# A change to a kernel

A Trainium2 kernel in raw Bass. Each change is traced through the code before it is run; then its result is given, and at the end why.

## The inputs

The reference program's inputs, by name, type and shape:

~~~text
x: float32 [2, 128, 256]
ctx_1024: float32 [2, 2048, 128]
mask_BxS2_bf1: bool [2, 2048]
L0_xattn_Wq: float32 [256, 2048]
L0_xattn_Wk: float32 [128, 1024]
L0_xattn_Wv: float32 [128, 1024]
L0_xattn_Wo: float32 [2048, 256]
L0_attn_w_qkv: float32 [256, 768]
L0_attn_w_out: float32 [256, 256]
L0_attn_q_gain: float32 [16]
L0_ffn_router_weight: float32 [8, 256]
L0_ffn_router_bias: float32 [8]
L0_ffn_gate_up_proj: float32 [8, 256, 512]
L0_ffn_gate_up_proj_bias: float32 [8, 512]
L0_ffn_down_proj: float32 [8, 256, 256]
L0_ffn_down_proj_bias: float32 [8, 256]
~~~

## The kernel

This version passes the check below. Parts that the changes do not touch are left out, as marked.

~~~python
import concourse.bass as bass
from concourse import mybir
from contextlib import ExitStack
import math
def perceiver_block(nc, x, ctx, ctxT, mask, Wq, WkT, WvT, Wo, w_qkv, w_out, q_gain, router_wT_, router_b,
                    gate_up, gate_up_biasT, down, down_bias, rope, out):
    f32, i32, f32r, bf16, u8 = mybir.dt.float32, mybir.dt.int32, mybir.dt.float32r, mybir.dt.bfloat16, mybir.dt.uint8
    ALU, ACT, AX = mybir.AluOpType, mybir.ActivationFunctionType, mybir.AxisListType
    P = 128
    B, T, D = x.shape
    DV, KEYS = ctxT.shape[0], ctxT.shape[2]
    DC = D // P
    H = Wo.shape[1]
    G = WkT.shape[1]
    KB = KEYS // P
    PAIRS = B * G
    SH = 16
    SD = D // SH
    E, TWO_I = gate_up.shape[0], gate_up.shape[2]
    IC = TWO_I // 2 // P
    SCALE = 1.0 / math.sqrt(P)
    MASKED = 2.0 ** 100
    CAUSAL = -3.0e38
    LN_EPS, UNIT_EPS = 1e-5, 1e-6
    ROOT_BITS = float(0x5F3759DF)
    ALPHA, LIMIT = 1.702, 7.0
    es = ExitStack()
    with es:
        at = {"next": (nc.sbuf_base + 63) // 64 * 64}
        def size(dt):
            return {f32: 4, f32r: 4, bf16: 2, u8: 1}[dt]
        def sb(name, shape, dt, over=None):
            n = size(dt)
# ... lines 34 to 39 left out
            else:
                offset = over["next"]
                over["next"] += n
                assert over["next"] <= over["end"], name
            return nc.alloc_sbuf_tensor_at(name, shape, dt, offset=offset)
        def region(nbytes):
            start = at["next"]
            at["next"] += nbytes
            return lambda skip=0: {"next": start + skip, "end": start + nbytes}
        def sem(name):
            return es.enter_context(nc.semaphore(name))
        ident = sb("ident", [P, P], f32)
        xt = sb("xt", [P, B, D], f32)
        wp_hi = sb("wp_hi", [P, H, D], f32r)
# ... lines 54 to 116 left out
        mask_u8 = sb("mask_u8", [P, B, KEYS], u8, o)
        h0 = sb("h0", [P, B, D], f32, o)
        hT0 = sb("hT0", [P, DC, B * T], f32, o)
        wp_lo = sb("wp_lo", [P, H, D], f32r, r_late())
        EA, DA = 3, 2
# ... lines 122 to 136 left out
        def per_row(name, shape, dt, piece, skip):
            out_ = []
            for b in range(B):
                o = r_ctx((2 * piece + b) * part + skip)
                out_.append(sb(f"{name}{b}", [P] + shape, dt, o))
                assert o["next"] <= r_ctx()["next"] + (2 * piece + b + 1) * part, name
            return out_
        qkz = per_row("qkz", [3, D], f32, 0, 0)
        qkT = per_row("qkT", [6, P], f32, 0, 3072)
# ... lines 146 to 166 left out
        norm_s = per_row("norm_s", [4, 2 * SH], f32, 1, 6144)
        stat_s = per_row("stat_s", [4, SH], f32, 1, 1280)
        lg = per_row("lg", [E], f32, 1, 1024)
        top = per_row("top", [8], f32, 1, 1056)
        gap = per_row("gap", [4], f32, 1, 1088)
        rank = per_row("rank", [E], f32, 1, 1120)
        pick = per_row("pick", [2, E], f32, 1, 1152)
        gates = per_row("gates", [2, E], f32, 1, 1216)
        assert at["next"] <= nc.sbuf_usable_end, at
        ps = es.enter_context(nc.psum_tensor("ps", [P, 8 * 512], f32))
        def bank(k, n=512):
            return ps[:, 512 * k:512 * k + n]
        x_in, wk_in, mask_in = sem("x_in"), [sem(f"wk_in{n}") for n in range(2)], sem("mask_in")
        ctx_in = [sem(f"ctx_in{n}") for n in range(4)]
        wq_in = [sem(f"wq_in{i}") for i in range(4)]
        wv_in, wo_in, small_in = sem("wv_in"), sem("wo_in"), sem("small_in")
        attn_w_in, down_b_in, out_stored = sem("attn_w_in"), sem("down_b_in"), sem("out_stored")
        gu_in, down_in = [sem(f"gu_in{e}") for e in range(E)], [sem(f"down_in{e}") for e in range(E)]
        ident_ready, consts_ready, pool_set = sem("ident_ready"), sem("consts_ready"), sem("pool_set")
        ln_stat, ln_aggr, ln_var, ln_rstd, ln_out = sem("ln_stat"), sem("ln_aggr"), sem("ln_var"), sem("ln_rstd"), sem("ln_out")
        prep_pe, prep_act, prep_dve, hT_copied = sem("prep_pe"), sem("prep_act"), sem("prep_dve"), sem("hT_copied")
        ctx_rounded, ctx_split = sem("ctx_rounded"), sem("ctx_split")
        mask_ready, acc_clear, attend_ready = sem("mask_ready"), sem("acc_clear"), sem("attend_ready")
        q_hi_ready, q_split_ready = sem("q_hi_ready"), sem("q_split_ready")
        scores_ready, scores_drained, nb_ready, exps = sem("scores_ready"), sem("scores_drained"), sem("nb_ready"), sem("exps")
        pT_ready, hi_ready, lo_ready = sem("pT_ready"), sem("hi_ready"), sem("lo_ready")
        u_ready, u_hi_ready, u_lo_ready, proj_ready, proj_added = sem("u_ready"), sem("u_hi_ready"), sem("u_lo_ready"), sem("proj_ready"), sem("proj_added")
        wprime_pe, wprime_hi, wprime_lo = sem("wprime_pe"), sem("wprime_hi"), sem("wprime_lo")
        sums_ready, inv_ready = sem("sums_ready"), sem("inv_ready")
        prep = [("hT", 0), ("q", 0), ("q", 1), ("qp", 0), ("q", 2), ("qp", 1), ("q", 3), ("qp", 2), ("q", 4), ("qp", 3),
                ("q", 5), ("qp", 4), ("q", 6), ("qp", 5), ("q", 7), ("qp", 6), ("qp", 7)]
        def engines_of(task):
            kind, n = task
            return {"hT": ("hT",), "q": ("act",), "qp": ("dve",)}[kind]
        def ctx_part(j):
            b, n = j // 8, j % 4
            if j // 4 % 2 == 0:
                keys = slice(n * 512, (n + 1) * 512)
                return ctxT_s[:, b, keys], ctxT_hi[:, b, keys], ctxT_lo[:, b, keys]
            blocks = slice(b * KB + 4 * n, b * KB + 4 * n + 4)
            return tuple(w[:, blocks, :].rearrange("p k c -> p (k c)") for w in (ctx_s, ctx_hi, ctx_lo))
        def evacuated(task):
            e = engines_of(task)[-1]
            if e == "hT":
                return hT_copied, 1
            upto = prep[:prep.index(task) + 1]
            return (prep_act if e == "act" else prep_dve), sum(e in engines_of(t) for t in upto)
        n_act = sum("act" in engines_of(t) for t in prep)
        n_dve = sum("dve" in engines_of(t) for t in prep)
        WPRIME_AT = (0, 1, 2, 3, 4, 5, 8, 9)
        def pair_loop(eng, body):
            body(0, 0)
            body(1, 1)
            with eng.Fori(1, G // 2) as two:
                body(two * 2, 2)
                body(two * 2 + 1, 3)
            for m in range(G, PAIRS + 2):
                body(m, m)
        def wait_above(eng, s, value, at_value):
            if at_value > 0:
                eng.wait_ge(s, value)
        def live(p):
            return 0 <= p < PAIRS
        def norm_count(n, b):
            return b if n == 0 else B + 2 * b + n - 1
        def norm_stats(dve, n, b, src):
            k = norm_count(n, b)
            dve.bn_stats(ln_st[:, n, b, :], src).then_inc(ln_stat, 1)
            dve.wait_ge(ln_stat, k + 1)
            dve.bn_aggr(ln_mv[:, n, b, :], ln_st[:, n, b, :]).then_inc(ln_aggr, 1)
            dve.wait_ge(ln_aggr, k + 1)
            dve.tensor_scalar(ln_ve[:, n, b:b + 1], ln_mv[:, n, b, 1:2], LN_EPS, None, ALU.add).then_inc(ln_var, 1)
        def norm_root(pool, n, b):
            k = norm_count(n, b)
            pool.wait_ge(ln_var, k + 1)
            pool.tensor_tensor(ln_rs[:, n, b:b + 1], ln_ve[:, n, b:b + 1], minus_half[:, 0:1], ALU.pow).then_inc(ln_rstd, 1)
        def norm_apply(dve, n, b, src, dst):
            k = norm_count(n, b)
            dve.wait_ge(ln_rstd, k + 1)
            dve.tensor_scalar(dst, src, ln_mv[:, n, b, 0:1], ln_rs[:, n, b:b + 1], ALU.subtract, ALU.mult).then_inc(ln_out, 1)
        s_ = {name: sem(name) for name in (
            "qk_copied", "rotated", "even_ready", "root_y", "norm_gain", "qkz_clear", "qk_final", "qk_pe",
            "squares", "v_pe", "v_ready", "self_nb", "self_exp", "self_pT", "self_y", "pT_copied",
            "yT_ready", "gap", "gap_exp", "gu_pe", "up_clip", "gate_min", "glu", "tanh_ready", "res_added",
            "root_u", "att_sum", "x1_ready", "norm_a", "norm_sums", "self_scores", "self_max", "att_inv",
            "x1_half", "self_inv", "self_sum", "inv_spread", "inv_turned", "inv_copied",
            "norm_pool", "self_proj", "x2_ready", "router_ready", "lg", "top", "cmp", "before", "above",
            "ranked", "gap_one", "second", "gap_inv", "both", "gates_ready", "gatesT", "gatesT_copied",
            "bias_ready", "res_init", "gate_raw", "act_ready", "up_raw", "down_ready", "hT1_pe",
            "hT1_ready", "qkTa_ready", "qkTb_ready", "hT2_pe", "hT2_ready", "qkTa_pe", "qkTb_pe",)}.__getitem__
        A_BANK, B_BANK = 2, 3
        S_BANK = [(2, 3, 2, 3), (2, 3, 4, 5)]
        T_BANK = [(2, 2, 2, 2), (2, 4, 5, 2)]
        R_BANK = 4
        S_SETS = [{0: (0, 1), 2: (2, 3)}, {0: (0, 1, 2, 3)}]
        Y_SETS = {1: (0, 1), 3: (2, 3)}
        def before_in(bank_, *lists):
            return [max([g + 1 for g, k in enumerate(banks) if k == bank_], default=0) for banks in lists]
        def run_steps(eng, step, steps):
            for name, n in steps:
                step(eng, name, n)
# ... lines 268 to 283 left out
        def beside(eng, m, i):
            return [(name, 0) if isinstance(name, str) else name
                    for name, e, slot in SELF_0 + EXPERTS_0 if e == eng and m == G + 2 + slot // 8 and i == slot % 8] \
                if isinstance(m, int) else []
        LAST, HALF_BANK = B * E - 1, 4
        def expert_of(n):
            return min(n, LAST)
        def inner_of(n):
            return [n - LAST] if n >= LAST else list(range(IC))
        def inner_cols(n):
            return slice(inner_of(n)[0] * T, (inner_of(n)[-1] + 1) * T)
        def gu_bank(n):
            return bank(HALF_BANK if n > LAST else n % 2)
        def run_tail(eng, step, names):
            run_steps(eng, step, [(name, 1) if isinstance(name, str) else name for name in names])
        def rotate(eng, name, b):
            if name == "rope":
# ... lines 301 to 303 left out
                HD = SD // 2
# ... lines 305 to 325 left out
        def over_sum(eng, g, b):
            eng.wait_ge(s_("self_inv"), 4 * b + g + 1)
            for n in range(4 * g, 4 * g + 4):
                last = eng.tensor_scalar(sm1[b][:, n, :], sm1[b][:, n, :], stat_s[b][:, 3, n:n + 1], None, ALU.mult)
            last.then_inc(s_("norm_pool"), 1)
        def pool_step(pool, name, b):
            if name == "x1":
                pool.wait_ge(u_ready, G * (b + 1))
                pool.memset(vz[b][:, :, :], 0.0)
                pool.memset(qkz[b][:, :, :], 0.0).then_inc(s_("qkz_clear"), 1)
                norm_root(pool, 1, b)
            elif name == "proj":
                norm_root(pool, 2, b)
            elif name in ("unit", "rope"):
                rotate(pool, name, b)
            elif name[0] == "N":
                over_sum(pool, int(name[1]), b)
        def act_step(act, name, b):
            def copy_out(wait_for, dst, src, done):
                act.wait_ge(s_(wait_for), b + 1)
                act.activation(dst, src, ACT.Copy).then_inc(s_(done), 1)
            if name == "hT1":
                copy_out("hT1_pe", hT1[b][:, :], bank(A_BANK, DC * P), "hT1_ready")
# ... lines 349 to 351 left out
            elif name == "qk":
                act.wait_ge(s_("qk_pe"), b + 1)
                act.activation(qk_c[b][:, :], bank(B_BANK), ACT.Copy).then_inc(s_("qk_copied"), 1)
            elif name == "v":
                act.wait_ge(s_("v_pe"), b + 1)
                act.wait_ge(s_("qkz_clear"), b + 1)
                v_v = bank(A_BANK, D).rearrange("p (n two d) -> p n two d", two=2, d=SD)
                for odd in range(2):
                    dst = vz[b][:, odd, :].rearrange("p (n two d) -> p n two d", two=2, d=SD)
                    last = act.activation(dst[:, :, odd, :], v_v[:, :, odd, :], ACT.Copy)
                last.then_inc(s_("v_ready"), 1)
            elif name == "qkTa":
# ... lines 364 to 376 left out
            elif name[0] == "T":
                g = int(name[1])
                act.wait_ge(s_("self_pT"), 4 * b + g + 1)
                if g >= 2:
                    act.wait_ge(s_("self_y"), 4 * b + g - 1)
                act.activation(p1T[b][:, g % 2, :, :], bank(T_BANK[b][g]), ACT.Copy).then_inc(s_("pT_copied"), 1)
            elif name == "R":
                act.wait_ge(s_("inv_turned"), 1)
                act.activation(rT[b][:, :], bank(R_BANK, D), ACT.Copy).then_inc(s_("inv_copied"), 1)
            elif name == "yT":
                act.wait_ge(s_("self_y"), 4 * b + 4)
                act.activation(yT[b][:, :], bank(B_BANK, DC * P), ACT.Copy).then_inc(s_("yT_ready"), 1)
            elif name == "hT2":
                copy_out("hT2_pe", hT2[b][:, :, :], bank(A_BANK, DC * P), "hT2_ready")
# ... lines 391 to 413 left out
        def store(act, b=B - 1):
            act.wait_ge(s_("res_added"), E * (b + 1))
            act.dma_start(out[b], res[b][:, :]).then_inc(out_stored, 16)
            if b == B - 1:
                act.wait_ge(out_stored, 16 * B)
        def newton(dve, b, k):
            y, s, u = norm_s[b][:, 2, :], norm_s[b][:, 1, :], norm_s[b][:, 0, :]
            dve.wait_ge(s_("root_y"), 4 * b + k + 1)
            dve.scalar_tensor_tensor(out=u, in0=y, scalar=-0.5, in1=y, op0=ALU.mult, op1=ALU.mult).then_inc(s_("root_u"), 1)
            dve.wait_ge(s_("root_u"), 6 * b + 2 * k + 1)
            dve.tensor_tensor(u, u, s, ALU.mult).then_inc(s_("root_u"), 1)
            dve.wait_ge(s_("root_u"), 6 * b + 2 * k + 2)
            dve.scalar_tensor_tensor(out=y, in0=u, scalar=1.5, in1=y, op0=ALU.add, op1=ALU.mult).then_inc(s_("root_y"), 1)
# ... lines 427 to 514 left out
                dve.tensor_tensor(cmp_b[b][:, :, :], cmp_b[b][:, :, :], lower[:, :, :], ALU.mult).then_inc(s_("before"), 1)
# ... lines 516 to 570 left out
        def pe_step(pe, name, b):
            if name == "hT1":
# ... lines 573 to 575 left out
                for c in range(DC):
                    mm = pe.transpose(bank(A_BANK)[:, c * P:(c + 1) * P], h1[b][:, c * P:(c + 1) * P], ident[:, :])
                mm.then_inc(s_("hT1_pe"), 1)
            elif name == "qk":
# ... lines 580 to 591 left out
            elif name in ("qkTa", "qkTb"):
# ... lines 593 to 595 left out
                for n in range(4) if name == "qkTa" else range(4, 6):
                    dst = bank(A_BANK if n < 4 else B_BANK)[:, n % 4 * P:(n % 4 + 1) * P]
                    mm = pe.transpose(dst, qkz[b][:, n // DC, n % DC * P:(n % DC + 1) * P], ident[:, :])
                mm.then_inc(s_(name + "_pe"), 1)
            elif name[0] == "S":
# ... lines 601 to 615 left out
            elif name[0] == "T":
# ... lines 617 to 626 left out
                for r in range(4):
                    mm = pe.transpose(bank(T_BANK[b][g])[:, r * P:(r + 1) * P], sm1[b][:, 4 * g + r, :], ident[:, :])
                mm.then_inc(s_("self_pT"), 1)
            elif name == "R":
                pe.wait_ge(s_("inv_spread"), 1)
                for c in range(DC):
                    mm = pe.transpose(bank(R_BANK)[:, c * P:(c + 1) * P], inv_b[b][:, c * P:(c + 1) * P], ident[:, :])
                mm.then_inc(s_("inv_turned"), 1)
            elif name[0] == "Y":
# ... lines 636 to 653 left out
            elif name == "hT2":
                pe.wait_ge(ln_out, norm_count(2, b) + 1)
                for c in range(DC):
                    mm = pe.transpose(bank(A_BANK)[:, c * P:(c + 1) * P], h1[b][:, c * P:(c + 1) * P], ident[:, :])
                mm.then_inc(s_("hT2_pe"), 1)
            elif name == "router":
# ... lines 660 to 663 left out
            elif name == "gT":
                pe.wait_ge(s_("gates_ready"), b + 1)
                pe.transpose(ps[0:E, 512 * A_BANK:512 * A_BANK + P], gates[b][:, 0, :], ident[:, :]).then_inc(s_("gatesT"), 1)
            elif name == "bias":
                pe.wait_ge(s_("gatesT_copied"), b + 1)
# ... lines 669 to 710 left out
            def wq_part(i):
                sp.dma_start(wq_s[:, i], Wq[:, i]).then_inc(wq_in[i], 16)
            def wk_part(i):
                sp.dma_start(wkT[:, i * G // 2:(i + 1) * G // 2, :], WkT[:, i * G // 2:(i + 1) * G // 2]).then_inc(wk_in[i], 16)
            def ctx_load(b, turned):
                if turned:
                    sp.dma_start(ctxT_s[:, b, :], ctxT[:, b]).then_inc(ctx_in[2 * b], 16)
                else:
                    sp.dma_start(ctx_s[:, b * KB:(b + 1) * KB, :], ctx[:, b]).then_inc(ctx_in[2 * b + 1], 16)
# ... lines 720 to 760 left out
        def _(pool):
            pool.memset(ident[:, :], 0.0).then_inc(pool_set, 1)
            pool.memset(minus_half[:, :], -0.5).then_inc(pool_set, 1)
            pool.memset(causal[:, :], 0.0).then_inc(pool_set, 1)
            pool.memset(lower[:, :, :], 1.0).then_inc(pool_set, 1)
            pool.wait_ge(pool_set, 4)
            pool.affine_select(out=ident[:, :], in_=ident[:, :], compare_op=ALU.not_equal, fill=1.0, base=0,
                               pattern=[[-1, P]], channel_multiplier=1).then_inc(ident_ready, 1)
            for b in range(B):
# ... lines 770 to 774 left out
            def split_ctx(j):
                raw, hi, lo = ctx_part(j)
                pool.wait_ge(ctx_rounded, j + 1)
                pool.tensor_tensor(lo, raw, hi.bitcast(f32), ALU.subtract).then_inc(ctx_split, 1)
            def split_q(m, par, m_at):
                if m_at >= 2:
                    pool.wait_ge(scores_ready, 8 * (m - 1))
                wait_above(pool, q_split_ready, m, m_at)
                src = qp[:, bass.ds(m * (2 * P), 2 * P)]
                pool.tensor_copy(q_pair[:, :], src)
                pool.tensor_copy(qs_hi[:, par, :], src).then_inc(q_hi_ready, 1)
                pool.wait_ge(q_hi_ready, m + 1)
                pool.tensor_tensor(qs_lo[:, par, :], q_pair[:, :], qs_hi[:, par, :].bitcast(f32), ALU.subtract)\
                    .then_inc(q_split_ready, 1)
            for j in range(4):
                split_ctx(j)
            for g in range(2):
                s, v = evacuated(("qp", g))
                pool.wait_ge(s, v)
                split_q(g, g, g)
            for j in range(4, 16):
                split_ctx(j)
            s, v = evacuated(("qp", G - 1))
            pool.wait_ge(s, v)
            with pool.Fori(1, G // 2) as two:
                split_q(two * 2, 0, 2)
                split_q(two * 2 + 1, 1, 3)
            for m in range(G, PAIRS):
                split_q(m, m % 2, m)
                if m == G + 3:
                    run_steps(pool, pool_step, [("x1", 0)])
                if m == G + 4:
                    run_steps(pool, pool_step, [("rope", 0), ("unit", 0)])
                if m == G + 5:
                    run_steps(pool, pool_step, [("N0", 0)])
                if m == G + 6:
                    run_steps(pool, pool_step, [("N1", 0), ("N2", 0), ("N3", 0)])
                if m == G + 7:
                    run_steps(pool, pool_step, [("proj", 0)])
            run_tail(pool, pool_step, ("x1", "rope", "proj"))
        @block.tensor
        def _(pe):
            pe.wait_ge(ident_ready, 1)
            def keep_clock(count):
                for _ in range(count):
                    pe.matmul(bank(7, P), ident[:, :], ident[:, :], start=True, stop=True)
            keep_clock(12)
            for k, task in enumerate(prep):
                kind, n = task
                if task == ("q", 0):
                    keep_clock(3)
                if k >= 8:
                    s, v = evacuated(prep[k - 8])
                    pe.wait_ge(s, v)
                bk = bank(k % 8)
                if kind == "hT":
                    pe.wait_ge(ln_out, B)
                    for c in range(DC):
                        for b in range(B):
                            mm = pe.transpose(bk[:, (c * B + b) * P:(c * B + b + 1) * P], h0[:, b, c * P:(c + 1) * P], ident[:, :])
                elif kind == "q":
                    if n == 0:
                        s, v = evacuated(("hT", 0))
                        pe.wait_ge(s, v)
                    if n % 2 == 0:
                        pe.wait_ge(wq_in[n // 2], 16)
                    for i in range(2):
                        for c in range(DC):
                            h = 2 * n + i
                            mm = pe.matmul(bk[:, i * B * T:(i + 1) * B * T], wq_s[:, h // 4, c, h % 4 * P:(h % 4 + 1) * P], hT0[:, c, :],
                                           start=(c == 0), stop=(c == DC - 1))
                elif kind == "qp":
                    s, v = evacuated(("q", n))
                    pe.wait_ge(s, v)
                    if n % (G // 2) == 0:
                        pe.wait_ge(wk_in[n // (G // 2)], 16)
                    mm = pe.matmul(bk, wkT[:, n, :], qT[:, n % 2, :], start=True, stop=True)
                mm.then_inc(prep_pe, 1)
            def banks_free(*banks):
                for k in range(len(prep) - 8, len(prep)):
                    if k % 8 in banks:
                        s, v = evacuated(prep[k])
                        pe.wait_ge(s, v)
            def wprime_step(g):
                if g == 0:
                    pe.wait_ge(wo_in, 16)
                    pe.wait_ge(wv_in, 16)
                if g < 2:
                    banks_free(2 + g)
                else:
                    pe.wait_ge(wprime_lo, g - 1)
                for i in range(2):
                    mm = pe.matmul(bank(2 + g % 2)[:, i * D:(i + 1) * D], wvT[:, g, :], wo_s[:, 2 * g + i, :], start=True, stop=True)
                mm.then_inc(wprime_pe, 1)
            banks_free(0, 1)
            pe.wait_ge(ctx_split, 4)
            def body(m, a):
                par = a % 2
                if a == 1:
                    pe.wait_ge(prep_act, n_act)
                    pe.wait_ge(prep_dve, n_dve)
                    pe.wait_ge(ctx_split, 8)
                    pe.wait_ge(small_in, 16 * 5)
                if a == G:
                    pe.wait_ge(ctx_split, 16)
                for i in range(8):
                    if live(a):
                        b, h = a // G, i // 4
                        if i == 0:
                            pe.wait_ge(q_split_ready, m + 1)
                        wait_above(pe, scores_drained, 8 * m + i - 1, 8 * a + i - 1)
                        dst = bank(i % 2)
                        keys = slice((i % 4) * 512, (i % 4 + 1) * 512)
                        qh, ql = qs_hi[:, par, h * P:(h + 1) * P], qs_lo[:, par, h * P:(h + 1) * P]
                        pe.matmul(dst, qh, ctxT_hi[:, b, keys], start=True, stop=False)
                        pe.matmul(dst, qh, ctxT_lo[:, b, keys], start=False, stop=False)
                        mm = pe.matmul(dst, ql, ctxT_hi[:, b, keys], start=False, stop=True)
                        mm.then_inc(scores_ready, 1)
                    if 8 * a + i in WPRIME_AT:
                        wprime_step(WPRIME_AT.index(8 * a + i))
                    if a == 1 and i == 7:
                        pe.wait_ge(wprime_lo, G)
                    d = 1 if i >= 2 else 2
                    t = (i - 2) % 8
                    if live(a - d) or live(a - (1 if i >= 4 else 2)):
                        wait_above(pe, lo_ready, 8 * m + i - 11, 8 * a + i - 11)
                    if live(a - d):
                        if t % 4 == 0:
                            pe.wait_ge(exps, 4 * (m - d) + 3 + t // 4)
                        for j in range(4):
                            kb, h = 2 * t + j // 2, j % 2
                            mm = pe.transpose(bank(4 + t % 2)[:, j * P:(j + 1) * P],
                                              probs[:, (a - d) % 2, h, kb * P:(kb + 1) * P], ident[:, :])
                        mm.then_inc(pT_ready, 1)
                    d = 1 if i >= 4 else 2
                    t = (i - 4) % 8
                    if live(a - d):
                        b = (a - d) // G
                        u_bank = bank(6 + (a - d) % 2, 2 * P)
                        for j in range(2):
                            kb = 2 * t + j
                            hi, lo = pT_hi[:, t % 4, j * 2 * P:(j + 1) * 2 * P], pT_lo[:, t % 4, j * 2 * P:(j + 1) * 2 * P]
                            ch, cl = ctx_hi[:, b * KB + kb, :], ctx_lo[:, b * KB + kb, :]
                            pe.matmul(u_bank, ch, hi, start=(kb == 0), stop=False)
                            pe.matmul(u_bank, ch, lo, start=False, stop=False)
                            mm = pe.matmul(u_bank, cl, hi, start=False, stop=(kb == KB - 1))
                        if t == 7:
                            mm.then_inc(u_ready, 1)
                    if i == 6 and live(a - 2):
                        b = (a - 2) // G
                        pe.wait_ge(u_lo_ready, m - 1)
                        for h in range(2):
                            dst = bank(6 + a % 2)[:, h * D:(h + 1) * D]
                            wh, wl = (w[:, bass.ds((m - 2 - G * b) * (2 * D) + h * D, D)] for w in (wp_hi_v, wp_lo_v))
                            uh, ul = u_hi[:, h * P:(h + 1) * P], u_lo[:, h * P:(h + 1) * P]
                            pe.matmul(dst, uh, wh, start=True, stop=False)
                            pe.matmul(dst, uh, wl, start=False, stop=False)
                            mm = pe.matmul(dst, ul, wh, start=False, stop=True)
                        mm.then_inc(proj_ready, 1)
                    run_steps(pe, pe_step, beside('pe', m, i))
            wp_hi_v, wp_lo_v = (w[:, :, :].rearrange("p h n -> p (h n)") for w in (wp_hi, wp_lo))
            pair_loop(pe, body)
            run_tail(pe, pe_step, [
                ("down", 0), ("gu", 2), "hT1", "qk", ("gu", 3), ("gu", 4), "v", "qkTa", "qkTb", ("down", 1), "S0",
                ("gu", 5), ("gu", 6), "T0", "T1", ("down", 2), "T2", "Y1", "T3", "R", "Y3", ("down", 3), "proj",
                ("gu", 7), ("down", 4), "hT2", ("down", 5), "router", ("gu", 8), ("gu", 9), ("gu", 10), ("down", 6),
                "gT", ("gu", 11), ("down", 7), ("gu", 12), ("down", 8), "bias", ("gu", 13), ("down", 9),
                ("down", 10), ("gu", 14), ("down", 11), ("gu", 15), ("down", 12), ("gu", 16), ("down", 13),
                ("down", 14), ("down", 15)])
        @block.scalar
        def _(act):
            def round_ctx(j):
                raw, hi, lo = ctx_part(j)
                if j % 4 == 0:
                    act.wait_ge(ctx_in[j // 4], 16)
                act.activation(hi, raw, ACT.Copy).then_inc(ctx_rounded, 1)
            for k, task in enumerate(prep):
                kind, n = task
                if "act" not in engines_of(task):
                    continue
                act.wait_ge(prep_pe, k + 1)
                bk = bank(k % 8)
                if n >= 2:
                    act.wait_ge(prep_pe, prep.index(("qp", n - 2)) + 1)
                act.activation(qT[:, n % 2, :], bk, ACT.Copy).then_inc(prep_act, 1)
                if n == 3:
                    for j in range(4):
                        round_ctx(j)
            for j in range(4, 8):
                round_ctx(j)
            def body(m, a):
                if a == 1:
                    act.wait_ge(small_in, 16 * 5)
                for i in range(8):
                    if a == 0 and i >= 4:
                        round_ctx(4 + i)
                    if a == 1 and i < 4:
                        round_ctx(12 + i)
                    if 8 * a + i in WPRIME_AT:
                        g = WPRIME_AT.index(8 * a + i)
                        act.wait_ge(wprime_pe, g + 1)
                        act.activation(wp_hi[:, 2 * g:2 * g + 2, :].rearrange("p g c -> p (g c)"), bank(2 + g % 2), ACT.Copy)\
                            .then_inc(wprime_hi, 1)
                    d = 1 if i >= 2 else 2
                    t = (i - 2) % 8
                    if live(a - d):
                        act.wait_ge(pT_ready, 8 * m + i - 9)
                        act.activation(pT_hi[:, t % 4, :], bank(4 + t % 2), ACT.Copy).then_inc(hi_ready, 1)
                    if i == 4 and live(a - 2):
                        act.wait_ge(u_ready, m - 1)
                        act.activation(u_hi[:, :], bank(6 + a % 2, 2 * P), ACT.Copy).then_inc(u_hi_ready, 1)
                    if i in (0, 3, 5, 7):
                        d, h, half = (0, 0, (i - 5) // 2) if i >= 5 else (1, 1, i // 3)
                        if live(a - d):
                            par, c = (a - d) % 2, 2 * h + half
                            act.wait_ge(nb_ready, 2 * (m - d) + h + 1)
                            act.activation(probs[:, par, h, half * 1024:(half + 1) * 1024],
                                           scores[:, h, half * 1024:(half + 1) * 1024], ACT.Exp,
                                           bias=neg_max[:, par, h:h + 1], scale=SCALE,
                                           accum_out=row_sum[:, par, c:c + 1]).then_inc(exps, 1)
                    run_steps(act, act_step, beside('act', m, i))
            pair_loop(act, body)
            run_tail(act, act_step, [
                "hT1", ("raw", 2), ("tanh", 1), "sq", "qk", ("raw", 3), "v", ("tanh", 2), "qkTa", "qkTb", ("raw", 4),
                ("tanh", 3), "S0", "S1", "S2", "T0", "T1", "S3", "T2", "T3", ("tanh", 4), "R", ("raw", 5),
                ("raw", 6), ("tanh", 5), ("raw", 7), "hT2", ("tanh", 6), ("tanh", 7), ("raw", 8), ("raw", 9), "rank",
                ("tanh", 8), ("raw", 10), ("tanh", 9), ("raw", 11), ("tanh", 10), ("raw", 12), ("tanh", 11),
                ("raw", 13), ("store", 0), ("tanh", 12), ("raw", 14), ("tanh", 13), ("tanh", 14), ("raw", 15),
                ("raw", 16), ("tanh", 15), ("tanh", 16)])
            store(act)
        @block.vector
        def _(dve):
            dve.memset(att_acc[:, :, :, :], 0.0).then_inc(acc_clear, 1)
            dve.wait_ge(x_in, 16)
            for b in range(B):
                norm_stats(dve, 0, b, xt[:, b, :])
            for b in range(B):
                norm_apply(dve, 0, b, xt[:, b, :], h0[:, b, :])
            dve.wait_ge(prep_pe, prep.index(("hT", 0)) + 1)
            dve.tensor_copy(hT0[:, :, :].rearrange("p c t -> p (c t)"), bank(prep.index(("hT", 0)) % 8)).then_inc(hT_copied, 1)
            for k, task in enumerate(prep):
                kind, n = task
                if "dve" not in engines_of(task):
                    continue
                bk = bank(k % 8)
                dve.wait_ge(prep_pe, k + 1)
                if kind == "qp":
                    for b in range(B):
                        last = dve.tensor_copy(qp[:, (b * G + n) * 2 * P:(b * G + n + 1) * 2 * P].rearrange("p (h t) -> p h t", h=2),
                                               bk.rearrange("p (h b t) -> p h b t", h=2, b=B)[:, :, b, :])
                    last.then_inc(prep_dve, 1)
                    if n == 3:
                        dve.wait_ge(mask_in, 16)
                        dve.tensor_scalar(mask_bias[:, :, :], mask_u8[:, :, :], 1.0, MASKED, ALU.subtract, ALU.mult).then_inc(mask_ready, 1)
            dve.wait_ge(mask_ready, 1)
            dve.wait_ge(acc_clear, 1)
            def add_head(m, a, h):
                b, par = (a - 2) // G, a % 2
                if h == 0:
                    dve.wait_ge(proj_ready, m - 1)
                    wait_above(dve, proj_added, m - 2, a - 2)
                    dve.wait_ge(inv_ready, m - 1)
                if a - 2 == PAIRS - 1:
                    if h == 0:
                        dve.wait_ge(s_("att_inv"), 1)
                        dve.wait_ge(s_("x1_ready"), B)
                    else:
                        dve.wait_ge(s_("x1_half"), 1)
                    dve.scalar_tensor_tensor(out=x1[b][:, :], in0=bank(6 + a % 2)[:, h * D:(h + 1) * D],
                                             scalar=att_inv[:, h:h + 1], in1=x1[b][:, :],
                                             op0=ALU.mult, op1=ALU.add).then_inc(proj_added if h else s_("x1_half"), 1)
                    return
                last = dve.scalar_tensor_tensor(out=att_acc[:, b, h, :], in0=bank(6 + a % 2)[:, h * D:(h + 1) * D],
                                                scalar=head_inv[:, par, h:h + 1], in1=att_acc[:, b, h, :],
                                                op0=ALU.mult, op1=ALU.add)
                if h == 1:
                    last.then_inc(proj_added, 1)
            def body(m, a):
                if a == 1:
                    dve.wait_ge(small_in, 16 * 5)
                for i in range(8):
                    d = 1 if i >= 2 else 2
                    t = (i - 2) % 8
                    if i == 7 and live(a - 2):
                        add_head(m, a, 0)
                    if live(a):
                        dve.wait_ge(scores_ready, 8 * m + i + 1)
                        wait_above(dve, exps, 4 * m + i // 2 - 3, 4 * a + i // 2 - 3)
                        wait_above(dve, scores_drained, 8 * m + i, 8 * a + i)
                    def low_parts():
                        if live(a - d):
                            dve.wait_ge(hi_ready, 8 * m + i - 9)
                            dve.tensor_tensor(pT_lo[:, t % 4, :], bank(4 + t % 2), pT_hi[:, t % 4, :].bitcast(f32),
                                              ALU.subtract).then_inc(lo_ready, 1)
                    if a != 1:
                        low_parts()
                    if live(a):
                        b, h, par = a // G, i // 4, a % 2
                        keys = slice((i % 4) * 512, (i % 4 + 1) * 512)
                        dve.tensor_tensor_reduce(scores[:, h, keys], bank(i % 2), mask_bias[:, b, keys], 1.0,
                                                 row_max[:, par, i - 1:i] if i % 4 else -MASKED,
                                                 ALU.add, ALU.max, row_max[:, par, i:i + 1]).then_inc(scores_drained, 1)
                        if i % 4 == 3:
                            dve.wait_ge(scores_drained, 8 * m + i + 1)
                            dve.tensor_scalar(neg_max[:, par, h:h + 1], row_max[:, par, i:i + 1], -SCALE, None,
                                              ALU.mult).then_inc(nb_ready, 1)
                            if isinstance(m, int) and m % G == 0 and i == 7:
                                dve.tensor_scalar(attend[:, b:b + 1], row_max[:, par, i:i + 1], -MASKED / 2, None,
                                                  ALU.is_gt).then_inc(attend_ready, 1)
                    if a == 1:
                        low_parts()
                    if i == 6 and live(a - 1):
                        par = (a - 1) % 2
                        dve.wait_ge(exps, 4 * m)
                        dve.tensor_reduce(head_sum[:, par, :], row_sum[:, par, :].rearrange("p (h two) -> p h two", two=2),
                                          AX.X, ALU.add).then_inc(sums_ready, 1)
                        dve.wait_ge(sums_ready, m)
                        dve.reciprocal(head_inv[:, par, :], head_sum[:, par, :]).then_inc(inv_ready, 1)
                    if i == 7 and live(a - 2):
                        add_head(m, a, 1)
                    if 8 * a + i in WPRIME_AT:
                        g = WPRIME_AT.index(8 * a + i)
                        dve.wait_ge(wprime_hi, g + 1)
                        dve.tensor_tensor(wp_lo[:, 2 * g:2 * g + 2, :].rearrange("p g c -> p (g c)"), bank(2 + g % 2),
                                          wp_hi[:, 2 * g:2 * g + 2, :].rearrange("p g c -> p (g c)").bitcast(f32), ALU.subtract)\
                            .then_inc(wprime_lo, 1)
                    if i == 4 and live(a - 2):
                        dve.wait_ge(u_hi_ready, m - 1)
                        dve.tensor_tensor(u_lo[:, :], bank(6 + a % 2, 2 * P), u_hi[:, :].bitcast(f32), ALU.subtract).then_inc(u_lo_ready, 1)
                    run_steps(dve, dve_step, beside('dve', m, i))
            pair_loop(dve, body)
            run_tail(dve, dve_step, [
                "stats1", ("bias", 0), "h1", ("clip", 2), "qk", "inv0", "inv1", "inv2", "unit", ("glu", 1),
                ("glu", 2), ("clip", 3), ("add", 0), ("add", 1), "S0", "S1", "S2", "S3", "Z0", "Z1", ("clip", 4),
                "Z2", "Z3", "R", ("glu", 3), ("glu", 4), "yT", ("add", 2), ("clip", 5), ("add", 3), "proj", "stats2",
                ("glu", 5), "h2", ("clip", 6), ("add", 4), ("add", 5), ("glu", 6), "router", ("clip", 7),
                ("clip", 8), "rank", ("glu", 7), "weigh", "gT", ("add", 6), ("clip", 9), ("glu", 8), ("glu", 9),
                ("clip", 10), ("clip", 11), ("add", 7), "bias", ("glu", 10), ("clip", 12), ("add", 8), ("add", 9),
                ("glu", 11), ("glu", 12), ("add", 10), ("clip", 13), ("clip", 14), ("glu", 13), ("add", 11),
                ("clip", 15), ("add", 12), ("glu", 14), ("clip", 16), ("glu", 15), ("add", 13), ("glu", 16),
                ("add", 14), ("add", 15)])
_INS = ['x', 'ctx_1024', 'ctx_turned', 'mask_BxS2_bf1', 'L0_xattn_Wq', 'L0_xattn_Wk', 'L0_xattn_Wv', 'L0_xattn_Wo', 'L0_attn_w_qkv',
        'L0_attn_w_out', 'L0_attn_q_gain', 'L0_ffn_router_weight', 'L0_ffn_router_bias', 'L0_ffn_gate_up_proj',
        'L0_ffn_gate_up_proj_bias', 'L0_ffn_down_proj', 'L0_ffn_down_proj_bias']
def _laid_out(inputs, width=128):
    import numpy as _np
    a = {name: _np.asarray(inputs[name]) for name in inputs}
    ctx, wq, wo = a['ctx_1024'], a['L0_xattn_Wq'], a['L0_xattn_Wo']
    batch, keys, dv = ctx.shape
    a['ctx_1024'] = ctx.reshape(batch, keys // width, width, dv).transpose(2, 0, 1, 3)
    a['ctx_turned'] = ctx.transpose(2, 0, 1)
    a['L0_xattn_Wq'] = wq.reshape(wq.shape[0] // width, width, 4, wq.shape[1] // 4).transpose(1, 2, 0, 3)
    for name in ('L0_xattn_Wk', 'L0_xattn_Wv'):
        a[name] = a[name].reshape(dv, -1, width).transpose(2, 1, 0)
    a['L0_xattn_Wo'] = wo.reshape(-1, width, wo.shape[1]).transpose(1, 0, 2)
    router, bias = a['L0_ffn_router_weight'], a['L0_ffn_gate_up_proj_bias']
    a['L0_ffn_router_weight'] = router.reshape(router.shape[0], -1, width).transpose(2, 1, 0)
    a['L0_ffn_gate_up_proj_bias'] = bias.reshape(bias.shape[0], -1, width, 2).transpose(2, 1, 3, 0)
    return a
_OUTS = [((2, 128, 256), 'float32')]
def _rope_table(tokens=128, width=16, base=10000.0):
    import numpy as _np
    half = width // 2
    freq = _np.float32(base) ** (-_np.arange(half, dtype=_np.float32) / _np.float32(half))
    theta = _np.arange(tokens, dtype=_np.float32)[:, None] * freq[None, :]
    c, s = _np.cos(theta), _np.sin(theta)
    return _np.stack([_np.concatenate([c, c], 1), _np.concatenate([-s, s], 1)], 1).astype(_np.float32)
def kernel(**inputs):
    import numpy as _np
# ... lines 1144 to 1149 left out
    for name in _INS + ['rope']:
# ... lines 1151 to 1154 left out
        args.append(nc.dram_tensor(f"in_{name}_dram", a.shape, _mybir.dt.from_np(a.dtype), kind="ExternalInput").ap())
    for i, (shape, dtype) in enumerate(_OUTS):
        dt = _mybir.dt.from_np(_np.dtype(dtype))
        args.append(nc.dram_tensor(f"out_{i}_dram", shape, dt, kind="ExternalOutput").ap())
    perceiver_block(nc, *args)
    r = _run(nc, [arrays], core_ids=[0])
    got = tuple(r.results[0][f"out_{i}_dram"] for i in range(len(_OUTS)))
    return got[0]
~~~

## The check

Each version is built for the chip and then run in the instruction-level simulator with its race detector on. The run must end, and the outputs must be finite and agree with the reference within bounds. A version can fail by a data race, a semaphore race, a deadlock, NaN or inf, wrong values, a read of memory that it has not written, or a refusal by the build. The simulator fills memory that was never written with NaN and refuses most reads of bytes that still belong to an earlier tile.

## Change 1, to the kernel above

~~~diff
--- before.py
+++ after.py
@@ -208,12 +208,13 @@
         def evacuated(task):
             e = engines_of(task)[-1]
             if e == "hT":
-                return hT_copied, 1
+                return hT_copied, 2
             upto = prep[:prep.index(task) + 1]
             return (prep_act if e == "act" else prep_dve), sum(e in engines_of(t) for t in upto)
         n_act = sum("act" in engines_of(t) for t in prep)
         n_dve = sum("dve" in engines_of(t) for t in prep)
-        WPRIME_AT = (0, 1, 2, 3, 4, 5, 8, 9)
+        HT_BANKS = (0, 6)
+        WPRIME_AT = (0, 1, 2, 4, 5, 7, 8, 10)
         def pair_loop(eng, body):
             body(0, 0)
             body(1, 1)
@@ -818,7 +819,7 @@
             def keep_clock(count):
                 for _ in range(count):
                     pe.matmul(bank(7, P), ident[:, :], ident[:, :], start=True, stop=True)
-            keep_clock(12)
+            keep_clock(10)
             for k, task in enumerate(prep):
                 kind, n = task
                 if task == ("q", 0):
@@ -831,7 +832,7 @@
                     pe.wait_ge(ln_out, B)
                     for c in range(DC):
                         for b in range(B):
-                            mm = pe.transpose(bk[:, (c * B + b) * P:(c * B + b + 1) * P], h0[:, b, c * P:(c + 1) * P], ident[:, :])
+                            mm = pe.transpose(bank(HT_BANKS[c])[:, b * P:(b + 1) * P], h0[:, b, c * P:(c + 1) * P], ident[:, :])
                 elif kind == "q":
                     if n == 0:
                         s, v = evacuated(("hT", 0))
@@ -866,6 +867,7 @@
                 for i in range(2):
                     mm = pe.matmul(bank(2 + g % 2)[:, i * D:(i + 1) * D], wvT[:, g, :], wo_s[:, 2 * g + i, :], start=True, stop=True)
                 mm.then_inc(wprime_pe, 1)
+            wprime_step(0)
             banks_free(0, 1)
             pe.wait_ge(ctx_split, 4)
             def body(m, a):
@@ -890,7 +892,7 @@
                         pe.matmul(dst, qh, ctxT_lo[:, b, keys], start=False, stop=False)
                         mm = pe.matmul(dst, ql, ctxT_hi[:, b, keys], start=False, stop=True)
                         mm.then_inc(scores_ready, 1)
-                    if 8 * a + i in WPRIME_AT:
+                    if 8 * a + i in WPRIME_AT[1:]:
                         wprime_step(WPRIME_AT.index(8 * a + i))
                     if a == 1 and i == 7:
                         pe.wait_ge(wprime_lo, G)
@@ -948,6 +950,8 @@
                 if j % 4 == 0:
                     act.wait_ge(ctx_in[j // 4], 16)
                 act.activation(hi, raw, ACT.Copy).then_inc(ctx_rounded, 1)
+            act.wait_ge(prep_pe, prep.index(("hT", 0)) + 1)
+            act.activation(hT0[:, 1, :], bank(HT_BANKS[1], B * T), ACT.Copy).then_inc(hT_copied, 1)
             for k, task in enumerate(prep):
                 kind, n = task
                 if "act" not in engines_of(task):
@@ -1011,7 +1015,7 @@
             for b in range(B):
                 norm_apply(dve, 0, b, xt[:, b, :], h0[:, b, :])
             dve.wait_ge(prep_pe, prep.index(("hT", 0)) + 1)
-            dve.tensor_copy(hT0[:, :, :].rearrange("p c t -> p (c t)"), bank(prep.index(("hT", 0)) % 8)).then_inc(hT_copied, 1)
+            dve.tensor_copy(hT0[:, 0, :], bank(HT_BANKS[0], B * T)).then_inc(hT_copied, 1)
             for k, task in enumerate(prep):
                 kind, n = task
                 if "dve" not in engines_of(task):
@@ -1092,8 +1096,8 @@
                         dve.reciprocal(head_inv[:, par, :], head_sum[:, par, :]).then_inc(inv_ready, 1)
                     if i == 7 and live(a - 2):
                         add_head(m, a, 1)
-                    if 8 * a + i in WPRIME_AT:
-                        g = WPRIME_AT.index(8 * a + i)
+                    if 8 * a + i - 1 in WPRIME_AT:
+                        g = WPRIME_AT.index(8 * a + i - 1)
                         dve.wait_ge(wprime_hi, g + 1)
                         dve.tensor_tensor(wp_lo[:, 2 * g:2 * g + 2, :].rearrange("p g c -> p (g c)"), bank(2 + g % 2),
                                           wp_hi[:, 2 * g:2 * g + 2, :].rearrange("p g c -> p (g c)").bitcast(f32), ALU.subtract)\
~~~

### Trace

1. Hunks in order.
 - `evacuated` returns `hT_copied, 2` for the hT task.
 - `HT_BANKS = (0, 6)` is new, and `WPRIME_AT` becomes (0, 1, 2, 4, 5, 7, 8, 10).
 - `keep_clock(12)` becomes 10, on bank 7.
 - The hT transposes go to banks 0 and 6, one per `c`.
 - `wprime_step(0)` moves before `banks_free(0, 1)`, and the loop uses `WPRIME_AT[1:]`.
 - ScalarE gains a copy of bank 6 into `hT0[:, 1, :]`.
 - VectorE copies only bank 0 into `hT0[:, 0, :]`.
 - VectorE's `wp_lo` step moves one position later.

2. Layout of hT0. The old bank column was `(c * B + b) * P` over 512 columns, copied flat to [c, t]. Now c=0 fills bank 0 columns 0..255 and c=1 fills bank 6 columns 0..255, with b at `b * P`. The two copies take `B * T` = 256 columns each into `hT0[:, 0, :]` and `hT0[:, 1, :]`. Every element is written once and in the same place. The operands are fp32 PSUM reads and SBUF writes on VectorE and ScalarE, both legal.

3. Are both copies ordered after the transposes? The last transpose (c=1, b=1) carries `mm.then_inc(prep_pe, 1)`. The Trainium skill's TensorE page states that matmuls start and complete in program order, so `prep_pe` 1 covers all four. VectorE and ScalarE each wait for `prep.index(("hT", 0)) + 1` = 1. The two readers use different banks, so they cannot collide.

4. Can the wait on `hT_copied` be met wrongly? There are two increments, one from each engine, and the wait is for the full 2. Neither engine alone can meet it. q0 makes that wait before its first read of `hT0`, and k=8 waits 2 again before rewriting bank 0. A literal wait on this semaphore in the left-out lines cannot be checked.

5. Bank 6 is also the prep bank of k=6 (q3) and k=14 (q7). Does k=6 overwrite c=1 before ScalarE has read it? k=6 has no wait from `k >= 8`, but PE is in order and q0 at k=1 already waited `hT_copied` 2. That closes it. Between the transposes and that wait there is only `keep_clock(3)`, which writes bank 7, not bank 6. The ten earlier clock matmuls also use bank 7, so they share no bank with either copy.

6. Does ScalarE's new first instruction block anything? It waits for `prep_pe` 1, which needs `ln_out` 2 from VectorE and Pool. Neither needs ScalarE for that in the printed lines. `round_ctx` comes later and is unaffected. `hT0` has no earlier writer in the printed code. Whichever later tile reuses its bytes is placed by left-out lines. `wp_lo` is a candidate, but its first write follows `scores_ready` 2, after every PE read of `hT0`.

7. `wprime_step(0)` placed early. It waits `wo_in`, `wv_in`, then `banks_free(2)`. The range 9..16 holds k=10 (q5) in bank 2, whose evacuation is `prep_act` 6. The earlier user k=2 was evacuated before k=10. So bank 2 is free when `start=True` writes it. Could the loads of Wo and Wv wait on scores, making a cycle? The SP lines that issue them are left out, and nothing printed says so.

8. Positions of the W' work, p = 8a+i.
 - PE: g0 before the loop, g1..g7 at 1, 2, 4, 5, 7, 8, 10.
 - ScalarE hi: 0, 1, 2, 4, 5, 7, 8, 10.
 - VectorE lo: 1, 2, 3, 5, 6, 8, 9, 11.
 
 At p=0 VectorE tests -1, which is in no tuple. For a=2 and up the test value is at least 15, so the Fori body emits none. All three engines emit eight, g in order.

9. Deadlock by hand. PE issues its scores at p before its step.
 - g2 at PE p=2 waits `wprime_lo` 1, made by VectorE at p=1. That needs `scores_ready` 2 (PE p=1) and `wprime_hi` 1 (ScalarE p=0, from g0).
 - g3 at p=4 waits 2, from VectorE p=2, needing scores 3 and hi 2 (PE g1 at p=1).
 - g4 at p=5 waits 3, from VectorE p=3, needing scores 4 and hi 3 (PE p=2).
 - g5 at p=7 waits 4, from VectorE p=5, needing scores 6 and hi 4 (PE p=4).
 - g6 at p=8 waits 5, from VectorE p=6, needing scores 7 and hi 5 (PE p=5).
 - g7 at p=10 waits 6, from VectorE p=8, needing scores 9 (PE p=8, before g6) and hi 6 (PE p=7).
 
 Each dependency points to an earlier PE action.

10. Other waits around them. VectorE at p=8 needs `exps` 1, from ScalarE p=5 after `nb_ready` 1 (VectorE p=3). ScalarE at p=8 needs `nb_ready` 2 (VectorE p=7). PE at p=10 then waits `exps` 3, which ScalarE makes at p=8 after hi g6. ScalarE p=10 takes hi g7 and then `pT_ready` 1, and PE p=10 gives both. VectorE p=10 does its scores and then waits `hi_ready` 1, which ScalarE makes at p=10. VectorE p=11 takes lo g7. `wprime_lo` 8 at PE p=15 is met. ScalarE also reaches `round_ctx(12..15)`, so Pool's `ctx_split` 16 completes.

11. Do banks 2 and 3 collide with the later lo read? PE rewrites the bank of g-2 only after `wprime_lo` g-1, and that lo itself waited for hi. hi(g+1) and lo(g) use opposite banks. Scores use banks 0 and 1, transposes 4 and 5, u 6 and 7. Self-attention use of banks 2 and 3 starts in slots at m ≥ G+2. No overlap.

12. PE's first use of `wp_hi` and `wp_lo` is at a=2, i=6, after its wait for `wprime_lo` 8 at p=15. Delaying the lo write by one position only moves it further from earlier users of its bytes.

13. No fault was found. The riskiest new access is ScalarE's read of bank 6, closed by q0's wait for `hT_copied` 2 before k=6. The remaining doubt is the left-out SP issue order behind `wo_in` and `wv_in`, and any unseen wait on `hT_copied`. The forecast is a pass.

Verdict before the run: it passes the check (chance of passing: 88 in 100).

### Result

The version passed the check. It also gave the right result on a Trainium2 chip.

## Why change 1 passed

A near version failed with a data race:

~~~text
PsumBankConflict: PSUM bank conflict (core 0): Activation READ(ps) and the earlier DVE READ(ps) both use PSUM bank 0, partitions 0-31, and nothing orders them: the earlier instruction is DVE instruction #10 and engine Activation is only synchronized with DVE instructions through #9.
Prior Instruction I-3360 : DVE TensorCopy wait:S[prep_pe]>=1 out=[dt.float32@hT0_99_set:[[512, 128], [1, 256]]] in=[dt.float32@ps_set:[[4096, 128], [1, 256]]]  update:S[hT_copied]++1
[cut]
~~~

From that version to this one:

~~~diff
--- before.py
+++ after.py
@@ -214,4 +214,5 @@
         n_act = sum("act" in engines_of(t) for t in prep)
         n_dve = sum("dve" in engines_of(t) for t in prep)
+        HT_BANKS = (0, 6)
         WPRIME_AT = (0, 1, 2, 4, 5, 7, 8, 10)
         def pair_loop(eng, body):
@@ -832,5 +833,5 @@
                     for c in range(DC):
                         for b in range(B):
-                            mm = pe.transpose(bk[:, (c * B + b) * P:(c * B + b + 1) * P], h0[:, b, c * P:(c + 1) * P], ident[:, :])
+                            mm = pe.transpose(bank(HT_BANKS[c])[:, b * P:(b + 1) * P], h0[:, b, c * P:(c + 1) * P], ident[:, :])
                 elif kind == "q":
                     if n == 0:
@@ -951,5 +952,5 @@
                 act.activation(hi, raw, ACT.Copy).then_inc(ctx_rounded, 1)
             act.wait_ge(prep_pe, prep.index(("hT", 0)) + 1)
-            act.activation(hT0[:, 1, :], bank(prep.index(("hT", 0)) % 8)[:, B * T:2 * B * T], ACT.Copy).then_inc(hT_copied, 1)
+            act.activation(hT0[:, 1, :], bank(HT_BANKS[1], B * T), ACT.Copy).then_inc(hT_copied, 1)
             for k, task in enumerate(prep):
                 kind, n = task
@@ -1015,5 +1016,5 @@
                 norm_apply(dve, 0, b, xt[:, b, :], h0[:, b, :])
             dve.wait_ge(prep_pe, prep.index(("hT", 0)) + 1)
-            dve.tensor_copy(hT0[:, 0, :], bank(prep.index(("hT", 0)) % 8, B * T)).then_inc(hT_copied, 1)
+            dve.tensor_copy(hT0[:, 0, :], bank(HT_BANKS[0], B * T)).then_inc(hT_copied, 1)
             for k, task in enumerate(prep):
                 kind, n = task
~~~

The change splits the hT0 evacuation between two engines. Both copies wait only for `prep_pe` 1, so VectorE and ScalarE may read PSUM at the same time, with nothing ordering one against the other. The line that keeps this legal is `HT_BANKS = (0, 6)`, used in `bank(HT_BANKS[c])[:, b * P:(b + 1) * P]` and in both copies: VectorE reads bank 0 and ScalarE bank 6.

The near version kept all four transposes in `bk`, which is bank 0. ScalarE read its columns `B * T:2 * B * T` while VectorE read the first 256. The message names that pair: an Activation READ and the DVE TensorCopy into `hT0`, both on bank 0, "and nothing orders them". The columns were disjoint and both accesses were reads, yet the PSUM page of the Trainium skill counts by bank and 32-partition quadrant, reads against reads included, and reports ScalarE-read with VectorE-read raising the error on trn2. The rule thus comes from the message and that page alike.

Bank 6 is also safe from reuse. Prep task k=6 writes it, but PE has by then passed q0's wait for `hT_copied` 2, which only both copies together can meet.

In the earlier kernel a single VectorE copy read the whole bank, so there was no second reader.

The trace in hindsight. The forecast was right. Step 3 decided it: "The two readers use different banks, so they cannot collide", with step 5 closing the reuse of bank 6.

Step 4 is true where it says "k=8 waits 2 again before rewriting bank 0". For k=8 the code calls `evacuated(prep[k - 8])`, which is the hT task, so the wait for 2 is right and the bank is `8 % 8` = 0. The tables of steps 8 and 9 also recount correctly.



Steps 6 and 7 rested on left-out lines, namely the byte placement of `hT0` and SP's issue of the loads behind `wo_in` and `wv_in`; step 4 left open an unseen wait on `hT_copied`. The passing run settles these for the simulator, and the chip run gave the right result.

To carry over. When one PSUM evacuation is split between VectorE and ScalarE with both released by the same semaphore and nothing ordering one against the other, check that their sources lie in different banks (or quadrants), since disjoint columns do not help, and that the next writer of each bank waits for the copy that reads it (here, with both counted on `hT_copied`, for both copies).
